# A change to a kernel

A Trainium2 kernel in Tile for eight cores. Each change is traced through the code before it is run; then its result is given, and at the end why.

## The inputs

From the reference program:

~~~python
kernel_name = 'mk_seq_postln_d1_jaxref_r8_814f01'
~~~

The reference program's inputs, by name, type and shape, before any split over the cores:

~~~text
L0_attn_x: bfloat16 [16, 512, 128]
L0_attn_Wq: bfloat16 [128, 1024]
L0_attn_Wk: bfloat16 [128, 1024]
L0_attn_Wv: bfloat16 [128, 1024]
L0_attn_Wg: bfloat16 [128, 1024]
L0_attn_Wo: bfloat16 [1024, 128]
L0_ffn_lin0_w: bfloat16 [128, 128]
L0_ffn_lin0_b: bfloat16 [128]
L0_ffn_swi1_w1: bfloat16 [128, 128]
L0_ffn_swi1_b1: bfloat16 [128]
L0_ffn_swi1_w2: bfloat16 [128, 128]
L0_ffn_swi1_b2: bfloat16 [128]
L0_ffn_gate_w: bfloat16 [8, 128]
L0_ffn_exp_w1: bfloat16 [8, 128, 128]
L0_ffn_exp_w3: bfloat16 [8, 128, 128]
L0_ffn_exp_w2: bfloat16 [8, 128, 128]
L0_ffn_sh_w1: bfloat16 [128, 256]
L0_ffn_sh_w3: bfloat16 [128, 256]
L0_ffn_sh_w2: bfloat16 [256, 128]
L0_ffn_lin1_w: bfloat16 [128, 128]
L0_ffn_lin1_b: bfloat16 [128]
L0_ffn_swi2_w1: bfloat16 [128, 128]
L0_ffn_swi2_b1: bfloat16 [128]
L0_ffn_swi2_w2: bfloat16 [128, 128]
L0_ffn_swi2_b2: bfloat16 [128]
~~~

## The kernel

This version passes the check below.

~~~python
import numpy as np
import ml_dtypes
import concourse.bass as bass
from concourse import mybir
BF = mybir.dt.bfloat16
FH = mybir.dt.float16
F32 = mybir.dt.float32
U16 = mybir.dt.uint16
ALU = mybir.AluOpType
AF = mybir.ActivationFunctionType
T = 512
D = 128
H = 8
G = 4
NC = 4
NE = 8
CORES = ("core_a", "core_b", "hbm")
LOW = (1, 2, 4, 8, 16)
def input_shard_spec():
    return {"L0_attn_x": (CORES, None, None)}
def _tables():
    p = np.arange(128)
    ident = np.eye(128, dtype=np.float32)
    place = np.zeros((128, 4, 128), np.float32)
    for j in range(4):
        place[32 * j:32 * j + 32, j, 32 * j:32 * j + 32] = np.eye(32)
    diag = np.tile(np.eye(32, dtype=np.float32), (4, 1))
    bf = np.concatenate([ident, place.reshape(128, 512), diag], axis=1).astype(ml_dtypes.bfloat16)
    masks = np.zeros((128, len(LOW), 16), np.uint16)
    s = p % 32
    for li, h in enumerate(LOW):
        for j in range(16):
            blk = j // h
            masks[:, li, j] = (s // (2 * h) == blk) & (s % (2 * h) < h)
    return bf, masks.reshape(128, -1)
def kernel(tc, ins, outs):
    nc = tc.nc
    out = outs[0]
    V, S, P, Y = nc.vector, nc.scalar, nc.gpsimd, nc.sync
    MM = nc.tensor.matmul
    tab_bf, tab_m = _tables()
    d_bf = nc.inline_tensor(tab_bf, name="tab_bf")
    d_m = nc.inline_tensor(tab_m, name="tab_m")
    from contextlib import ExitStack
    with ExitStack() as es:
        es.enter_context(tc.block(name="body", schedule_with_timeline_sim=True))
        cp = es.enter_context(tc.sbuf_pool(name="const", bufs=1))
        wp = es.enter_context(tc.sbuf_pool(name="work", bufs=2))
        pp = es.enter_context(tc.psum_pool(name="ps", bufs=2))
        xt = cp.tile([128, 2, NC, D], BF, name="xt")
        xin = ins["L0_attn_x"]
        def load_x(s):
            Y.dma_start(out=xt[:, s], in_=xin[s].rearrange("(c p) d -> p c d", p=128))
        load_x(0)
        tb = cp.tile([128, 128 + 512 + 32], BF, name="tb")
        S.dma_start(out=tb[:], in_=d_bf[:, :])
        mk = cp.tile([128, len(LOW), 16], U16, name="mk")
        ident = tb[:, 0:128]
        place = tb[:, 128:640].rearrange("p (j m) -> p j m", j=4)
        dmask = tb[:, 640:672]
        def load(name, eng, shape=None, pat=None, **kw):
            ap = ins[name]
            if pat:
                src = ap.rearrange(pat, **kw)
            else:
                src = ap[tuple(slice(None) for _ in ap.shape)]
            t = cp.tile(list(src.shape), BF, name="w_" + name)
            eng.dma_start(out=t[:], in_=src)
            return t
        wk = load("L0_attn_Wk", Y)
        wq = load("L0_attn_Wq", S)
        wg = load("L0_attn_Wg", Y)
        S.dma_start(out=mk[:].rearrange("p l j -> p (l j)"), in_=d_m[:, :])
        load_x(1)
        wv = load("L0_attn_Wv", Y)
        wo = load("L0_attn_Wo", S, pat="(h v) d -> v h d", v=128)
        lin0 = load("L0_ffn_lin0_w", Y)
        s1w1 = load("L0_ffn_swi1_w1", Y)
        s1w2 = load("L0_ffn_swi1_w2", Y)
        gw = load("L0_ffn_gate_w", Y)
        ew1 = load("L0_ffn_exp_w1", Y, pat="e d h -> d e h")
        ew3 = load("L0_ffn_exp_w3", Y, pat="e d h -> d e h")
        ew2 = load("L0_ffn_exp_w2", Y, pat="e h d -> h e d")
        shw1 = load("L0_ffn_sh_w1", Y)
        shw3 = load("L0_ffn_sh_w3", Y)
        shw2 = load("L0_ffn_sh_w2", Y, pat="(a h) d -> h a d", h=128)
        lin1 = load("L0_ffn_lin1_w", Y)
        s2w1 = load("L0_ffn_swi2_w1", Y)
        s2w2 = load("L0_ffn_swi2_w2", Y)
        bcol = cp.tile([128, 4], BF, name="bcol")
        for i, n in enumerate(("lin0_b", "swi1_b1", "swi1_b2", "lin1_b")):
            Y.dma_start(out=bcol[:, i:i + 1], in_=ins["L0_ffn_" + n].rearrange("(p o) -> p o", o=1))
        brow = cp.tile([1, 2, D], BF, name="brow")
        for i, n in enumerate(("swi2_b1", "swi2_b2")):
            Y.dma_start(out=brow[:, i, :], in_=ins["L0_ffn_" + n].rearrange("(o d) -> o d", o=1))
        ones = cp.tile([128, 128], BF, name="ones")
        V.memset(ones[:], 1.0)
        mhalf = cp.tile([128, 32], F32, name="mhalf")
        V.memset(mhalf[:], -0.5)
        bcf = cp.tile([128, 4], F32, name="bcf")
        S.activation(bcf[:, 0:1], mhalf[:, 0:1], AF.Sigmoid)
        xT = cp.tile([128, 2, T], BF, name="xT")
        def transpose_x(s):
            tp = pp.tile([128, T], BF, name="tp", tag="low", bufs=2)
            for c in range(NC):
                nc.tensor.transpose(tp[:, c * 128:(c + 1) * 128], xt[:, s, c, :], ident)
            V.tensor_copy(xT[:, s, :], tp[:])
        transpose_x(0)
        wvo = cp.tile([128, H, D], BF, name="wvo")
        def make_wvo():
            wvT = cp.tile([128, H, D], BF, name="wvT")
            for hh in range(2):
                tp = pp.tile([128, T], BF, name="tp", tag="low", bufs=2)
                for j in range(4):
                    h = hh * 4 + j
                    nc.tensor.transpose(tp[:, j * 128:(j + 1) * 128], wv[:, h * 128:(h + 1) * 128], ident)
                V.tensor_copy(wvT[:, hh * 4:hh * 4 + 4, :].rearrange("p h d -> p (h d)"), tp[:])
            for hh in range(2):
                ps = pp.tile([128, 4, D], F32, name="wvops", tag="A", bufs=2)
                for j in range(4):
                    MM(ps[:, j, :], wvT[:, hh * 4 + j, :], wo[:, hh * 4 + j, :], start=True, stop=True)
                V.tensor_copy(wvo[:, hh * 4:hh * 4 + 4, :], ps[:])
        def project(s, gr, st, first):
            q = wp.tile([128, T, G], BF, name="q", bufs=4)
            k = wp.tile([128, T, G], BF, name="k", bufs=4)
            al = wp.tile([128, T, G], FH, name="al", bufs=4)
            sqk = wp.tile([128, T, G], BF, name="sqk", bufs=3)
            sqq = wp.tile([128, T, G], BF, name="sqq", bufs=3)
            st.update(q=q, k=k, al=al, sqk=sqk, sqq=sqq)
            n = 0
            todo = [(k, wk, AF.Copy), (q, wq, AF.Copy), (al, wg, AF.Sigmoid)]
            if not first:
                todo = todo[2:] + todo[:2]
            for dst, w, f in todo:
                for j in range(G):
                    tag = "A" if first and n % 2 else "proj"
                    n += 1
                    ps = pp.tile([128, T], F32, name="proj", tag=tag, bufs=2)
                    h = gr * G + j
                    MM(ps[:], w[:, h * 128:(h + 1) * 128], xT[:, s, :], start=True, stop=True)
                    if first and dst is k:
                        V.tensor_copy(dst[:, :, j], ps[:])
                    else:
                        S.activation(dst[:, :, j], ps[:], f)
                        if not first and dst is not al:
                            S.activation((sqk if dst is k else sqq)[:, :, j], ps[:], AF.Square)
                    if j % 2:
                        yield
        def norms(st, x):
            sq = st["sq" + x]
            ps = pp.tile([128, NC, G], F32, name="ssps", tag="low", bufs=2)
            for c in range(NC):
                for g in range(G):
                    MM(ps[:, c, g:g + 1], sq[:, c * 128:(c + 1) * 128, g], ones[:, 0:1], start=True, stop=True)
            ss = wp.tile([128, NC, G], F32, name="ss" + x)
            V.tensor_scalar(ss[:], ps[:], 1e-24, None, ALU.max)
            r = wp.tile([128, NC, G], F32, name="r" + x)
            P.tensor_tensor(r[:].rearrange("p c g -> p (c g)"), ss[:].rearrange("p c g -> p (c g)"), mhalf[:, 0:NC * G], ALU.pow)
            st["r" + x] = r
        def obank(name, c, tags=("o", "proj")):
            tag = tags[c % 2]
            return pp.tile([128, G, D], F32, name=name, tag=tag, bufs=1 if tag == "o" else 2)
        def values(s, gr, st):
            v = wp.tile([128, NC, G, D], BF, name="v")
            st["v"] = v
            r = st["rk"]
            for c in range(NC):
                ps = obank("vps", c, ("o", "proj") if st["first"] else ("A", "A"))
                MM(ps[:], xT[:, s, c * 128:(c + 1) * 128], wvo[:, gr * G:(gr + 1) * G, :], start=True, stop=True)
                if c % 2:
                    for g in range(G):
                        S.activation(v[:, c, g, :], ps[:, g, :], AF.Copy, scale=r[:, c, g:g + 1])
                else:
                    V.tensor_tensor(v[:, c], ps[:], r[:, c, :].unsqueeze(2).to_broadcast([128, G, D]), ALU.mult)
                yield
        def attend(st):
            q, k, al = st["q"], st["k"], st["al"]
            Q = wp.tile([128, T, G], BF, name="Q")
            pw = {1: al}
            for h in (2, 4, 8, 16, 32, 64, 128):
                pw[h] = wp.tile([128, T // h, G], FH, name="P%d" % h)
            ad = wp.tile([128, G, NC, 32], BF, name="ad")
            A = wp.tile([128, G, NC, 128], BF, name="A")
            off = wp.tile([128, G, 6, 128], BF, name="off")
            st.update(A=A, off=off)
            V.tensor_tensor(Q[:], q[:], al[:], ALU.mult)
            for h in (1, 2, 4, 8, 16, 32, 64):
                Pe = pw[h][:].rearrange("p (n two) g -> p n two g", two=2)
                P.tensor_tensor(pw[2 * h][:], Pe[:, :, 0, :], Pe[:, :, 1, :], ALU.mult)
            ps = pp.tile([128, G, NC, 32], F32, name="low0", tag="low", bufs=2)
            for g in range(G):
                for c in range(NC):
                    for j in range(4):
                        t0 = c * 128 + 32 * j
                        MM(ps[32 * j:32 * j + 32, g, c, :], k[:, t0:t0 + 32, g], q[:, t0:t0 + 32, g], start=True, stop=True,
                           tile_position=(0, 32 * j))
            V.tensor_tensor(ad[:].rearrange("p g c j -> p (g c) j"), ps[:].rearrange("p g c j -> p (g c) j"),
                            dmask.unsqueeze(1).to_broadcast([128, G * NC, 32]), ALU.mult)
            yield
            def up(h):
                Pe = pw[h][:].rearrange("p (n two) g -> p n two g", two=2)
                n = T // (2 * h)
                Qv = Q[:].rearrange("p (n two h) g -> p n two h g", two=2, h=h)
                Kv = k[:].rearrange("p (n two h) g -> p n two h g", two=2, h=h)
                q0 = {64: 1, 128: 1}.get(h, 0)
                k1 = {64: 3, 128: 1}.get(h, n)
                if h == 1:
                    V.tensor_tensor(Qv[:, :, 1, 0, :], Qv[:, :, 1, 0, :], Pe[:, :, 0, :], ALU.mult)
                    V.tensor_tensor(Kv[:, :, 0, 0, :], Kv[:, :, 0, 0, :], Pe[:, :, 1, :], ALU.mult)
                else:
                    V.tensor_tensor(Qv[:, q0:, 1, :, :], Qv[:, q0:, 1, :, :],
                                    Pe[:, q0:, 0, :].unsqueeze(2).to_broadcast([128, n - q0, h, G]), ALU.mult)
                    kp = P if h >= 32 and not st.get("lead") else V
                    kp.tensor_tensor(Kv[:, :k1, 0, :, :], Kv[:, :k1, 0, :, :],
                                    Pe[:, :k1, 1, :].unsqueeze(2).to_broadcast([128, k1, h, G]), ALU.mult)
            if st["first"]:
                S.activation(st["sqq"][:].rearrange("p t g -> p (t g)"), q[:].rearrange("p t g -> p (t g)"), AF.Square)
            for li, h in enumerate(LOW):
                ps = pp.tile([128, G, NC, 16], F32, name="low", tag="low", bufs=2)
                for g in range(G):
                    for c in range(NC):
                        for j in range(4):
                            t0 = c * 128 + 32 * j
                            rhs = Q[:, t0:t0 + 32, g].rearrange("p (n two h) -> p n two h", two=2, h=h)[:, :, 1, :]
                            MM(ps[32 * j:32 * j + 32, g, c, :], k[:, t0:t0 + 32, g], rhs, start=True, stop=True,
                               tile_position=(0, 32 * j))
                n = 16 // h
                adv = ad[:].rearrange("p g c (n two h) -> p (g c) n two h", two=2, h=h)[:, :, :, 1, :]
                V.copy_predicated(
                    adv,
                    mk[:, li, :].rearrange("p (n h) -> p n h", h=h).unsqueeze(1).to_broadcast([128, G * NC, n, h]),
                    ps[:].rearrange("p g c (n h) -> p (g c) n h", h=h))
                up(h)
                if h == 2:
                    norms(st, "k")
                if h == 8:
                    norms(st, "q")
                yield
            dg = []
            for g in range(G):
                ps = pp.tile([128, NC, 128], F32, name="Aps", tag="A", bufs=2)
                for j in range(4):
                    MM(ps[:, :, 32 * j:32 * j + 32], place[:, j, :], ad[:, g], start=(j == 0), stop=True, skip_group_check=True)
                dg.append(ps)
                for c in range(NC):
                    for b in (0, 64):
                        t0 = c * 128 + b
                        MM(ps[b:b + 32, c, b + 32:b + 64], k[:, t0:t0 + 32, g], Q[:, t0 + 32:t0 + 64, g], start=False, stop=True,
                           tile_position=(0, b), skip_group_check=True)
                S.activation(A[:, g], ps[:], AF.Copy)
            up(32)
            yield
            for g2 in range(2):
                ps = pp.tile([128, 2, NC, 64], F32, name="A64", tag="A", bufs=2)
                for gg in range(2):
                    g = g2 * 2 + gg
                    for c in range(NC):
                        t0 = c * 128
                        MM(ps[0:64, gg, c, :], k[:, t0:t0 + 64, g], Q[:, t0 + 64:t0 + 128, g], start=True, stop=True)
                S.activation(A[0:64, 2 * g2:2 * g2 + 2, :, 64:128], ps[0:64], AF.Copy)
            up(64)
            yield
            for g2 in range(2):
                ps = pp.tile([128, 2, 2, 128], F32, name="o128", tag="A", bufs=2)
                for gg in range(2):
                    g = g2 * 2 + gg
                    for b in range(2):
                        t0 = b * 256
                        MM(ps[:, gg, b, :], k[:, t0:t0 + 128, g], Q[:, t0 + 128:t0 + 256, g], start=True, stop=True)
                S.activation(off[:, 2 * g2:2 * g2 + 2, 0:2, :], ps[:], AF.Copy)
            up(128)
            yield
            for g in range(G):
                ps = pp.tile([128, 2, 256], F32, name="o256", tag="A", bufs=2)
                for b in range(2):
                    MM(ps[:, b, :], k[:, b * 128:(b + 1) * 128, g], Q[:, 256:512, g], start=True, stop=True)
                S.activation(off[:, g, 2:6, :].rearrange("p b t -> p (b t)"), ps[:].rearrange("p b t -> p (b t)"), AF.Copy)
            yield
        OFF = {(0, 1): 0, (2, 3): 1, (0, 2): 2, (0, 3): 3, (1, 2): 4, (1, 3): 5}
        def outputs(st, res, c0, c1, tags):
            A, off, v, r = st["A"], st["off"], st["v"], st["rq"]
            for c in range(c0, c1):
                ps = obank("ops", c, tags)
                for g in range(G):
                    for i in range(c + 1):
                        lhsT = A[:, g, c, :] if i == c else off[:, g, OFF[(i, c)], :]
                        MM(ps[:, g, :], lhsT, v[:, i, g, :], start=(i == 0), stop=(i == c))
                ob = wp.tile([128, G, D], BF, name="ob", bufs=5)
                V.tensor_tensor(ob[:], ps[:], r[:, c, :].unsqueeze(2).to_broadcast([128, G, D]), ALU.mult)
                for g in range(G):
                    MM(res[:, c, :], ident, ob[:, g, :], start=False, stop=True, skip_group_check=True)
                yield
        def layernorm(src, dst, n, on_act):
            st = wp.tile([128, NC, 6], F32, name="st", bufs=3)
            mv = wp.tile([128, NC, 2], F32, name="mv", bufs=3)
            for c in range(n):
                V.bn_stats(st[:, c, :], src[:, c, :])
            for c in range(n):
                V.bn_aggr(mv[:, c, :], st[:, c, :])
            ve = wp.tile([128, NC], F32, name="ve", bufs=3)
            V.tensor_scalar(ve[:, 0:n], mv[:, 0:n, 1], 1e-5, None, ALU.add)
            rs = wp.tile([128, NC], F32, name="rs", bufs=3)
            P.tensor_tensor(rs[:, 0:n], ve[:, 0:n], mhalf[:, 0:n], ALU.pow)
            if on_act:
                nm = wp.tile([128, NC], F32, name="nm", bufs=3)
                V.scalar_tensor_tensor(nm[:, 0:n], mv[:, 0:n, 0], -1.0, rs[:, 0:n], ALU.mult, ALU.mult)
            for c in range(n):
                if on_act:
                    S.activation(dst[:, c, :], src[:, c, :], AF.Identity, bias=nm[:, c:c + 1], scale=rs[:, c:c + 1])
                else:
                    V.tensor_scalar(dst[:, c, :], src[:, c, :], mv[:, c, 0:1], rs[:, c:c + 1], ALU.subtract, ALU.mult)
        gwT = cp.tile([128, NE], BF, name="gwT")
        def ffn(x1, n, tags, pool_sc, key):
            N = n * 128
            tb2, tb1, tby = tags
            nb = dict(proj=2, low=2, A=2, o=1, res=1)
            def p2():
                if n <= 2:
                    t = pp.tile([128, 2, N], F32, name="fp2", tag=tb2, bufs=nb[tb2])
                    return t[:, 0, :], t[:, 1, :]
                return [pp.tile([128, N], F32, name="fps%d" % i, tag=tb2, bufs=nb[tb2])[:] for i in range(2)]
            def p1(dt=F32):
                return pp.tile([128, N], dt, name="fp1", tag=tb1, bufs=nb[tb1])
            def wt(name, bufs=2, dt=BF):
                return wp.tile([128, T], dt, name=name, bufs=bufs)[:, 0:N]
            tp = p1(BF)
            for c in range(n):
                nc.tensor.transpose(tp[:, c * 128:(c + 1) * 128], x1[:, c, :], ident)
            x1T = wt("x1T")
            V.tensor_copy(x1T, tp[:])
            a = p1()
            MM(a[:], lin0[:], x1T, start=True, stop=True)
            h0 = wt("h0")
            S.activation(h0, a[:], AF.Identity, bias=bcf[:, 0:1])
            a = p2()
            MM(a[0], s1w1[:], h0, start=True, stop=True)
            MM(a[1], s1w2[:], h0, start=True, stop=True)
            sl = wt("sl", 5)
            S.activation(sl, a[0], AF.Silu, bias=bcf[:, 1:2])
            h1 = wt("h1")
            V.scalar_tensor_tensor(h1, a[1], bcf[:, 2:3], sl, ALU.add, ALU.mult)
            yield
            lg = pp.tile([128, n, NE], F32, name="lg", tag=tb1, bufs=nb[tb1])
            for c in range(n):
                MM(lg[:, c, :], h1[:, c * 128:(c + 1) * 128], gwT[:], start=True, stop=True)
            rt = lambda name, w=NE, dt=F32: wp.tile([128, NC, w], dt, name=name)[:, 0:n, :]
            lgs = rt("lgs")
            V.tensor_copy(lgs, lg[:])
            m8 = rt("m8")
            for c in range(n):
                V.max(m8[:, c, :], lgs[:, c, :])
            dl = rt("dl")
            V.tensor_tensor(dl, lgs, m8[:, :, 0:1].to_broadcast([128, n, NE]), ALU.subtract)
            th = rt("th")
            S.activation(th, dl, AF.Tanh, scale=0.5)
            keep = rt("keep")
            V.tensor_tensor(keep, lgs, m8[:, :, 3:4].to_broadcast([128, n, NE]), ALU.is_ge)
            den = rt("den")
            V.tensor_scalar(den, th, -1.0, 1.0, ALU.mult, ALU.add)
            V.reciprocal(den, den)
            ex = rt("ex")
            V.scalar_tensor_tensor(ex, th, 1.0, den, ALU.add, ALU.mult)
            V.tensor_tensor(ex, ex, keep, ALU.mult)
            sm = wp.tile([128, NC], F32, name="sm")[:, 0:n]
            V.tensor_reduce(sm, ex, mybir.AxisListType.X, ALU.add)
            rc = wp.tile([128, NC], F32, name="rc")[:, 0:n]
            V.reciprocal(rc, sm)
            cw = rt("cw", NE, BF)
            V.tensor_tensor(cw, ex, rc.unsqueeze(2).to_broadcast([128, n, NE]), ALU.mult)
            yield
            y = pp.tile([128, N], F32, name="y", tag=tby, bufs=nb[tby])
            order = [NE, NE + 1] + list(range(NE))
            for k, e in enumerate(order):
                a = p2()
                if e < NE:
                    MM(a[0], ew1[:, e, :], h1, start=True, stop=True)
                    MM(a[1], ew3[:, e, :], h1, start=True, stop=True)
                    w2 = ew2[:, e, :]
                else:
                    b = e - NE
                    MM(a[0], shw1[:, b * 128:(b + 1) * 128], h1, start=True, stop=True)
                    MM(a[1], shw3[:, b * 128:(b + 1) * 128], h1, start=True, stop=True)
                    w2 = shw2[:, b, :]
                sl = wt("sl", 5)
                S.activation(sl, a[0], AF.Silu)
                if e < NE:
                    cb = p1()
                    for c in range(n):
                        MM(cb[:, c * 128:(c + 1) * 128], cw[:, c, e:e + 1].to_broadcast([128, 128]), ident, start=True, stop=True)
                    cs = wt("cs", 4)
                    S.activation(cs, cb[:], AF.Copy)
                m = wt("m", 4)
                V.tensor_tensor(m, a[1], sl, ALU.mult)
                if e < NE:
                    sc = wt("sc", 4)
                    (P if pool_sc(e) else V).tensor_tensor(sc, cs, m, ALU.mult)
                    m = sc
                MM(y[:], w2, m, start=(k == 0), stop=(k == NE + 1))
                yield
            yb = wt("yb")
            S.activation(yb, y[:], AF.Copy)
            a = p1()
            MM(a[:], lin1[:], yb, start=True, stop=True)
            h2 = wt("h2")
            S.activation(h2, a[:], AF.Identity, bias=bcf[:, 3:4])
            a = p2()
            h2v = h2.rearrange("d (p c) -> d p c", c=n)
            x1v = x1T.rearrange("d (p c) -> d p c", c=n)
            for b, w in ((0, s2w1), (1, s2w2)):
                MM(a[b], ones[0:1, :], brow[:, b, :].unsqueeze(1).to_broadcast([1, n, D]), start=True, stop=True, skip_group_check=True)
                for c in range(n):
                    MM(a[b][:, c * 128:(c + 1) * 128], h2v[:, :, c], w[:], start=False, stop=True, skip_group_check=True)
            sl = wt("sl", 5)
            S.activation(sl, a[0], AF.Silu)
            pr = wt("pr")
            V.tensor_tensor(pr, a[1], sl, ALU.mult)
            xr = pp.tile([128, n, D], F32, name="xr", tag=tby, bufs=nb[tby])
            for c in range(n):
                MM(xr[:, c, :], x1v[:, :, c], ident, start=True, stop=True, skip_group_check=True)
            MM(xr[:].rearrange("p c d -> p (c d)"), ident, pr, start=False, stop=True, skip_group_check=True)
            layernorm(xr, fin[key].rearrange("p (c d) -> p c d", d=D), n, False)
            yield
        PARTS = ((0, 0, 4), (1, 0, 2), (1, 2, 2))
        every = [cp.tile([128, 8, n * D], BF, name="every%d" % i) for i, (_, _, n) in enumerate(PARTS)]
        fin = [cp.tile([128, n * D], BF, name="fin%d" % i)[:] for i, (_, _, n) in enumerate(PARTS)]
        def late_setup():
            transpose_x(1)
            yield
            make_wvo()
            yield
            tp = pp.tile([128, T], BF, name="tp", tag="low", bufs=2)
            nc.tensor.transpose(tp[:, 0:NE], gw[:], ident[0:NE, 0:NE])
            V.tensor_copy(gwT[:], tp[:, 0:NE])
            V.tensor_copy(bcf[:], bcol[:])
            yield
        def run(*gens):
            gens = list(gens)
            while gens:
                for g in list(gens):
                    if next(g, gens) is gens:
                        gens.remove(g)
        def chain(*parts):
            for p in parts:
                yield from p()
        def prep(s, gr, st, first=False):
            yield from project(s, gr, st, first)
            if first:
                V.tensor_tensor(st["sqk"][:], st["k"][:], st["k"][:], ALU.mult)
            yield
        def attn(s, gr, st):
            yield from attend(st)
            yield from values(s, gr, st)
        def start_res(s, tag, bufs):
            res = pp.tile([128, NC, D], F32, name="res", tag=tag, bufs=bufs)
            MM(res[:].rearrange("p c d -> p (c d)"), ident, xt[:, s].rearrange("p c d -> p (c d)"), start=True, stop=True,
               skip_group_check=True)
            return res
        def outs_ln(res, sts, c0, c1, x1, tags):
            for a in zip(*[outputs(st, res, c0, c1, tags) for st in sts]):
                yield
            layernorm(res[:, c0:c1], x1[:], c1 - c0, True)
            yield
        def new_x1(n):
            return wp.tile([128, NC, D], BF, name="x1", bufs=3)[:, 0:n, :]
        def send(i):
            s, c0, n = PARTS[i]
            with tc.collective(replica_groups=[list(range(8))], shared_outs=[every[i][:]], sems=1) as cc:
                (recv,) = cc.sems
                cc.remote_dma_broadcast_einops(every[i][:], fin[i], remote_sem=recv, repeat="R p f -> S p R f")
                cc.wait_inc(recv, 16, acquire=[every[i][:]])
            ov = out.rearrange("(r two) (c0 p c) d -> two c0 p r (c d)", two=2, p=128, c=n)[s, c0 // n]
            for hh, eng in ((0, Y), (1, S)):
                eng.dma_start(out=ov[:, 4 * hh:4 * hh + 4], in_=every[i][:, 4 * hh:4 * hh + 4, :])
        sts = [dict(first=i < 2, lead=i == 0) for i in range(4)]
        def steps(gen, n):
            for _ in range(n):
                if next(gen, gen) is gen:
                    return
                yield
        HALF = 5
        at = [attn(i // 2, i % 2, sts[i]) for i in range(4)]
        run(prep(0, 0, sts[0], True))
        run(steps(at[0], HALF), prep(0, 1, sts[1], True))
        run(late_setup())
        run(at[0], steps(at[1], HALF), prep(1, 0, sts[2]))
        run(at[1], steps(at[2], HALF), prep(1, 1, sts[3]))
        res0 = start_res(0, "res", 1)
        x10 = new_x1(4)
        run(outs_ln(res0, sts[:2], 0, 4, x10, ("o", "proj")))
        run(at[2], at[3])
        res1 = start_res(1, "A", 2)
        xa, xb = new_x1(2), new_x1(2)
        run(outs_ln(res1, sts[2:], 0, 2, xa, ("low", "low")))
        run(outs_ln(res1, sts[2:], 2, 4, xb, ("low", "low")))
        run(ffn(x10, 4, ("proj", "o", "res"), lambda e: True, 0))
        send(0)
        run(ffn(xa, 2, ("low", "A", "res"), lambda e: e % 2, 1),
            ffn(xb, 2, ("proj", "o", "A"), lambda e: e % 2, 2))
        send(1)
        send(2)
~~~

## The check

Each version is built for the chip and then run in the instruction-level simulator with its race detector on. The run must end, and the outputs must be finite and agree with the reference within bounds. A version can fail by a data race, a semaphore race, a deadlock, NaN or inf, wrong values, a read of memory that it has not written, or a refusal by the build. The simulator fills memory that was never written with NaN and refuses most reads of bytes that still belong to an earlier tile. Tile gives a tile its slot at its first write; tiles of one tag take their slots in the order in which the code first writes them, while other ready work may be reordered; a deadlock over slots is found when the kernel is built.

## Change 1, to the kernel above

~~~diff
--- before.py
+++ after.py
@@ -480,10 +480,10 @@
         HALF = 5
         at = [attn(i // 2, i % 2, sts[i]) for i in range(4)]
         run(prep(0, 0, sts[0], True))
-        run(steps(at[0], HALF), prep(0, 1, sts[1], True))
+        run(steps(at[0], HALF), chain(lambda: prep(0, 1, sts[1], True), lambda: prep(1, 0, sts[2])))
         run(late_setup())
-        run(at[0], steps(at[1], HALF), prep(1, 0, sts[2]))
-        run(at[1], steps(at[2], HALF), prep(1, 1, sts[3]))
+        run(at[0], steps(at[1], HALF), prep(1, 1, sts[3]))
+        run(at[1], steps(at[2], HALF))
         res0 = start_res(0, "res", 1)
         x10 = new_x1(4)
         run(outs_ln(res0, sts[:2], 0, 4, x10, ("o", "proj")))
~~~

### Trace

1. The diff, in order.
   - Hunk line A: the second `run` pairs `steps(at[0], HALF)` with a `chain` of `prep(0, 1, sts[1], True)` and `prep(1, 0, sts[2])`. It moves the tracing of `project(1, 0, ...)`, which touches `xT[:, 1, :]`, PSUM tag "proj", and tags q, k, al, sqk, sqq.
   - Hunk line B: `run(late_setup())` stays where it was, now after the moved prep.
   - Hunk line C: the fourth `run` takes `prep(1, 1, sts[3])` in place of `prep(1, 0, sts[2])`.
   - Hunk line D: the fifth `run` loses its prep and keeps `at[1]` and `steps(at[2], HALF)`.

2. Names and generators. `chain` calls each part and does `yield from p()`, so the lambdas return generators, and the constant arguments inside them carry no late-binding hazard. `run` loops until its list is empty, so both preps are traced completely before `late_setup()` is entered.

3. Trips of the second `run`. `prep(0, 1)` yields six times in `project` (12 matmuls, a yield after every second one) and once more at its end. `steps(at[0], 5)` gives five steps meanwhile. At about the eighth round the chain enters `prep(1, 0)`. With `first` False the order is al, k, q, so its first matmul is `MM(ps[:], w[:, h * 128:(h + 1) * 128], xT[:, s, :], ...)` with w = wg, h = 0, s = 1.

4. Who writes `xT[:, 1, :]` before that matmul? `xT` is one `cp` tile of shape [128, 2, 512]. Its only writer is `V.tensor_copy(xT[:, s, :], tp[:])` in `transpose_x`. The direct call is `transpose_x(0)`, which fills only s = 0. The call for s = 1 is the first statement of `late_setup`. `load_x(1)` fills `xt`, a different tile. So in traced order no write of the second half precedes the read.

5. Could scheduling put the copy first? Dependencies follow traced accesses: a read followed by a write of the same bytes is a write-after-read, so the later `tensor_copy` is made to wait for the matmuls. Reordering of ready work cannot turn this into read-after-write. The 12 matmuls of `prep(1, 0)` (4 al, 4 k, 4 q) therefore all stream 512 columns of bf16 that nothing wrote, on every schedule.

6. Does the tile's slot hide it? `xT` gets its slot at the s = 0 copy, so the tile exists and a build has no missing slot to object to. It is in a bufs=1 pool under its own name, so the bytes are not another tile's leftovers. They are never-written memory, filled with NaN. The consumers `S.activation(dst[:, :, j], ps[:], f)` and the Square would then spread NaN into al, k, q, sqk and sqq of `sts[2]`.

7. Does a slot cycle stop the build earlier? sqk and sqq have bufs=3: preps (0,0), (0,1), (1,0) take slots 0, 1, 2, and `prep(1, 1)` reuses slot 0. `norms(st, "k")` at h = 2 and `norms(st, "q")` at h = 8 fall in steps three and five of `at[0]`, already traced within HALF = 5. The old readers of slot 0 thus precede the new writer. The q, k, al tags have four buffers for four preps. This suspicion closes.

8. PSUM in the second `run`: `prep(1, 0)` uses only "proj" (bufs 2). Each bank is evacuated by ACT, including the extra Square read, before the next use. `attend`'s first half uses "low" and `prep(0, 1)` uses "A" and "proj". No tile there is held across a wait on a later one.

9. Other moved reads. wg, wk and wq were loaded before any prep. `prep(1, 1)` runs after `late_setup`, so its `xT[:, 1, :]` is written. `values` for `at[0]` reads `wvo` in the fourth `run`, still after `make_wvo`. `steps(at[2], HALF)` stays after `prep(1, 0)`. Only `prep(1, 0)` is misplaced.

10. Weighing. The fault is certain: twelve matmuls read the second half of `xT` before its sole writer, `transpose_x(1)`, and the tracked order preserves that inversion, so it is not a race. NaN further on is the consequence; the first fault met is the read of memory never written. A pass looks very unlikely, and the only real uncertainty is whether it is reported as the unwritten read or as the NaN it yields.

Verdict before the run: it reads memory that it has not written, or goes out of bounds (chance of passing: 2 in 100).

### Result

The version read memory that it had not written, or went out of bounds.

~~~text
concourse.bass_interp.WorkerFailure: Worker process crashed during simulation: 1 (exit code 1), 2 (exit code 1), 3 (exit code 1), 4 (exit code 1), 5 (exit code 1), 6 (exit code 1), 7 (exit code 1), 8 (exit code 1)
Worker 1 raised RuntimeError: Attempt to read data for sbuf tensor xT_161 (id: 32) accessed memory that's uninitialized
(The other workers' errors are in this exception's `raised`, and on stderr.)
~~~

## Trying a fix

Steps 3 to 5 of the trace found this fault: the message's `xT_161` is the tile `xT`, whose half `xT[:, 1, :]` `prep(1, 0)` reads before `transpose_x(1)` in `late_setup` writes it. The moved prep must keep its place, so that one transpose has to be traced ahead of the second `run`.

~~~diff
--- before.py
+++ after.py
@@ -425,6 +425,4 @@
         fin = [cp.tile([128, n * D], BF, name="fin%d" % i)[:] for i, (_, _, n) in enumerate(PARTS)]
         def late_setup():
-            transpose_x(1)
-            yield
             make_wvo()
             yield
@@ -481,4 +479,5 @@
         at = [attn(i // 2, i % 2, sts[i]) for i in range(4)]
         run(prep(0, 0, sts[0], True))
+        transpose_x(1)
         run(steps(at[0], HALF), chain(lambda: prep(0, 1, sts[1], True), lambda: prep(1, 0, sts[2])))
         run(late_setup())
~~~

The copy into `xT[:, 1, :]` now precedes all its readers. It needs only `xt` and `ident`, and its "low" tile is released by that copy. The new order of first writes for `sqq` is `sts[0]`, `sts[2]`, `sts[1]`, `sts[3]`; the fourth reuses a buffer whose reader, the norm at h = 8 of `at[0]`, is already traced. A slot deadlock from the moved prep is the small remaining risk. Chance of passing: 93 in 100.

The patched version passed the check.

The pass confirms that `xT[:, 1, :]` is written before every read, and that the new slot order builds; the patched version was not run on a chip. The patch cures the fault and keeps both moved preps. It gives up only the late place of the call `transpose_x(1)`, which now takes a "low" buffer ahead of the first half of `at[0]`. The call did not have to stand ahead of the second `run`, as was said before the run: it must only be traced before `prep(1, 0)`, so a place in the `chain` between the two preps would also do. Moving `run(late_setup())` above the second `run` is another place, not run.

## Why change 1 failed

The rule is that Tile takes dependencies from the order in which the code makes the accesses. A copy that comes after its reader in the code becomes a write after a read, and no schedule can turn it into the reader's source. Before the change, `run(late_setup())` stood ahead of the first s = 1 prep and protected these matmuls.

A chip would be harmed too: by the code's order the projections for s = 1 would use whatever bytes SBUF held (not run).

The trace in hindsight. The verdict before the run was right. Steps 4 and 5 decided it. The result settles the doubt in step 10, since the unwritten read was reported and not a NaN downstream.

Step 7 counts the steps of `at[0]` rightly: `attend` yields once before the `LOW` loop, so h = 1, 2, 4, 8 are resumptions two to five. Its slot order is false for sqq: where `first` is True that tile is first written in `attend`, so `prep(1, 0)` writes its sqq in the second `run`, before `at[1]` writes that of `sts[1]` in the fourth. The order of first writes is therefore (0,0), (1,0), (0,1), (1,1). The fourth still finds the reader of the (0,0) tile traced earlier, so the suspicion closes all the same, and the patched version, which has this order, built and passed.

Step 6's spread of NaN was not seen, because the simulator stopped at the read.

To carry over. When a generator or stage is moved earlier in a Tile kernel, check for each slice it reads that the call writing that slice is still traced before it, since one half of a tile being written says nothing of the other.
